# A change to a kernel

A Trainium2 kernel in raw Bass. Each change is traced through the code before it is run; then its result is given, and at the end why.

## The inputs

From the reference program:

~~~python
kernel_name = 'mk_gnn_ffn_d1_gnn_r8_e8e657'
~~~

The reference program's inputs, by name, type and shape:

~~~text
x: float32 [1250, 768]
src: int32 [40000]
dst: int32 [40000]
L0_gnn_W1: float32 [768, 1024]
L0_gnn_a_src1: float32 [4, 256]
L0_gnn_a_dst1: float32 [4, 256]
L0_gnn_b1: float32 [1024]
L0_gnn_g1: float32 [1024]
L0_gnn_be1: float32 [1024]
L0_gnn_Wr1: float32 [768, 1024]
L0_gnn_br1: float32 [1024]
L0_gnn_W2: float32 [1024, 768]
L0_gnn_a_src2: float32 [1, 768]
L0_gnn_a_dst2: float32 [1, 768]
L0_gnn_b2: float32 [768]
L0_gnn_g2: float32 [768]
L0_gnn_be2: float32 [768]
L0_gnn_Wr2: float32 [1024, 768]
L0_gnn_br2: float32 [768]
L0_ffn_Wqk: float32 [768, 1536]
L0_ffn_bqk: float32 [1536]
L0_ffn_Wv: float32 [3, 768, 256]
L0_ffn_bv: float32 [3, 256]
L0_ffn_conv_w: float32 [256, 1, 3]
L0_ffn_conv_b: float32 [256]
L0_ffn_glob: float32 [4, 256]
L0_ffn_pos_bias: float32 [64, 64]
L0_ffn_Wg1: float32 [768, 32]
L0_ffn_bg1: float32 [32]
L0_ffn_Wg2: float32 [32, 3]
L0_ffn_bg2: float32 [3]
L0_ffn_Wp: float32 [768, 768]
L0_ffn_bp: float32 [768]
~~~

## The kernel

This version passes the check below. Parts that the changes do not touch are left out, as marked.

~~~python
import concourse.bass as bass
from concourse import mybir
from contextlib import ExitStack
FP32 = mybir.dt.float32
FP32R = mybir.dt.float32r
FP16 = mybir.dt.float16
BF16 = mybir.dt.bfloat16
I32 = mybir.dt.int32
U16 = mybir.dt.uint16
ALU = mybir.AluOpType
ACT = mybir.ActivationFunctionType
AX = mybir.AxisListType
NODES, C_IN = 1250, 768
P = 128
NB = 10
NPAD = NB * P
KT = C_IN // P
HEADS, HID = 4, 256
HC = HEADS * HID
HKT = HC // P
EDGES, EDGE_P = 40000, 125
CHUNKS = EDGES // EDGE_P
GROUP = 4
# ... lines 24 to 28 left out
ABSENT = -1.0e30
BANK = 512
class Chain:
    def __init__(self, eng, sem, links=0, turn=0):
        self.eng, self.sem, self.links, self.turn, self.n = eng, sem, links, turn, 0
    def __call__(self, instruction):
        instruction.then_inc(self.sem, 1)
        self.n += 1
        self.eng.wait_ge(self.sem, self.turn * self.links + self.n)
    def end(self):
        assert self.n == self.links, self.n
# ... lines 40 to 45 left out
                def _(pool):
                    nc.clear_and_free_semaphores(sems)
    ctx.callback(clear)
    def sb(name, shape, dt):
        return ctx.enter_context(nc.sbuf_tensor(name, shape, dt))
    def ps(name, shape, dt=FP32):
        return ctx.enter_context(nc.psum_tensor(name, shape, dt))
    def sem(name):
        sems.append(nc.alloc_semaphore(name))
        return sems[-1]
    return sb, ps, sem
def blocks_by_two(eng):
    with eng.Fori(0, NB // 2) as turn:
        for u in (0, 1):
            yield turn * 2 + u, u, turn
def x_loads(b, u):
    return (b - u) * 8 + 16
def one_ahead(eng, early, late, done=0, peel=False):
# ... lines 64 to 77 left out
class PartedWeight:
    def __init__(self, sem, name, w, buffers, parts, kt):
        self.tiles = w.rearrange("(k p) n -> k p n", p=P)
# ... lines 81 to 116 stand in the diff
        table = sb("table", [1, 3, NB], I32)
        shifted = sb("shifted", [P, NPAD + (NB - 1) * P], BF16)
# ... lines 119 to 124 stand in the diff
        sums = [ps(f"sums{u}", [P, 3 * BANK]) for u in (0, 1)]
        stored = [sem(f"stored{u}") for u in (0, 1)]
# ... lines 127 to 132 stand in the diff
            return [eng.value_load(table[0:1, i, bass.ds(b, 1)], min_val=0, max_val=m)
                    for i, m in enumerate((GROUPS - 1, GROUPS, GROUPS * (NB - 1)))]
        def first_chunk(eng, first, i):
            return nc.s_assert_within(
                eng.snap((first + i) * GROUP), 0, CHUNKS - GROUP,
                skip_runtime_bounds_check_because="the table's ends lie within the groups")
# ... lines 139 to 155 left out
        def _(pool):
            pool.iota(upward[:, :], pattern=[[1, GROUPS], [0, GROUP]], base=1, channel_multiplier=0,
                      allow_small_or_imprecise_dtypes=True).then_inc(consts, 1)
            pool.iota(downward[:, :], pattern=[[-1, GROUPS], [0, GROUP]], base=GROUPS,
# ... lines 160 to 165 stand in the diff
                               compare_op=ALU.not_equal, fill=1.0, base=0, pattern=[[-1, P]],
                               channel_multiplier=1).then_inc(ids_ready, 1)
            pool.wait_ge(span_ready, 1)
            pool.partition_all_reduce(span_all[0:EDGE_P, :], span[0:EDGE_P, :], EDGE_P,
                                      bass.bass_isa.ReduceOp.max).then_inc(span_reduced, 1)
            for weight in parted:
                weight.low(pool)
        @block.vector
        def _(dve):
# ... lines 175 to 181 stand in the diff
            for b in range(NB):
                link(dve.tensor_scalar(member[:, :], block_f[:, :], float(b), None, ALU.is_equal))
# ... lines 184 to 189 left out
            end, start, groups, total = (row[0:1, i, :] for i in range(4))
# ... lines 191 to 202 left out
            dve.wait_ge(ids_ready, 1)
            with dve.Fori(0, NB) as b:
                first, groups, before = bounds(dve, b)
                with dve.Fori(0, groups) as i:
                    turn = before + i
                    slot = dve.snap((turn % 2) * GROUP)
# ... lines 209 to 217 stand in the diff
                    last.then_inc(hot_ready, 1)
        @block.tensor
        def _(pe):
            pe.sem_inc(slots_free, 2)
            pe.wait_ge(ids_ready, 3)
            pe.wait_ge(table_ready, 1)
            for b, u, _ in blocks_by_two(pe):
                first, groups, before = bounds(pe, b)
# ... lines 226 to 230 left out
                              skip_group_check=True)
                with pe.Fori(0, groups) as i:
# ... lines 233 to 238 stand in the diff
                            last = pe.matmul(sums[u][:, n:n + w], dst_hot[0:EDGE_P, bass.ds(slot + j, 1), :],
                                             src_hot[0:EDGE_P, bass.ds(slot + j, 1), n:n + w],
                                             start=False, stop=True, skip_group_check=True)
                    last.then_inc(slots_free, 1)
        @block.scalar
        def _(act):
            act.sem_inc(sums_free, 2)
# ... lines 246 to 256 stand in the diff
    stats_ready, root_ready, passed, count = pool_sems
    parts = width // 2 if width // 2 <= BANK else BANK
# ... lines 259 to 261 left out
    split_wait(dve, passed)
    dve.bn_aggr(stats[:, 0:2], stats[:, 8:8 + 6 * n]).then_inc(stats_ready, 1)
    dve.wait_ge(root_ready, count)
    return dve.tensor_scalar(out, value, stats[:, 0:1], stats[:, 3:4], ALU.subtract, ALU.mult)
def root(nc, pool, stats, eps_half, chain):
    chain(pool.tensor_tensor(stats[:, 2:3], stats[:, 1:2], eps_half[:, 0:1], ALU.add))
    return pool.tensor_tensor(stats[:, 3:4], stats[:, 2:3], eps_half[:, 1:2], ALU.pow)
def split_products(a, b):
# ... lines 270 to 291 stand in the diff
    PARTS = [(n, min(BANK, F - n)) for n in range(0, F, BANK)]
    with ExitStack() as ctx:
        sb, ps, sem = scope(nc, ctx)
        L = f"_p{heads}"
        skip_bias = sb("skip_bias" + L, [P, F], FP32)
        att = sb("att" + L, [P, 2, F], FP32)
        xt = [sb(f"xt{L}{u}", [P, C], FP32) for u in (0, 1)]
        xT = [[sb(f"xT{part}{L}{u}", [P, kt, P], FP32R) for part in (0, 1)] for u in (0, 1)]
        stats = [sb(f"stats{L}{u}", [P, 24], FP32) for u in (0, 1)]
# ... lines 301 to 304 left out
        parted = PartedWeight(sem, "late" + L, late_skips, [t[:, :] for t in out], skips, kt) if late_skips is not None else None
        ps_t = ps("ps_t" + L, [P, 2 * BANK])
# ... lines 307 to 316 left out
        x_in, res_in, skip_out = ([sem(f"{n}{L}{u}") for u in (0, 1)] for n in ("x_in", "res_in", "skip_out"))
        block = ctx.enter_context(nc.Block())
# ... lines 319 to 321 left out
        def _(sp):
            for b, u, _ in blocks_by_two(sp):
                sp.wait_ge(x_free, b + 1)
                sp.dma_start(xt[u][:, :], rows_of(x, b)).then_inc(x_in[u], 16)
        @block.gpsimd
        def _(pool):
# ... lines 328 to 333 left out
            if normalized:
                for b, u, _ in blocks_by_two(pool):
                    chain = Chain(pool, pool_order, 1, b)
# ... lines 337 to 339 left out
            if residual is not None:
                for b, u, _ in blocks_by_two(pool):
                    pool.wait_ge(skip_out[u], x_loads(b, u))
                    pool.dma_start(out[u][:, :], rows_of(residual, b)).then_inc(res_in[u], 16)
                    pool.wait_ge(res_in[u], x_loads(b, u))
                    pool.tensor_tensor(out[u][:, :], out[u][:, :], skip_bias[:, :], ALU.add).then_inc(biased, 1)
        @block.vector
        def _(dve):
# ... lines 348 to 361 stand in the diff
                                  xT[u][0][:, :, :], ALU.subtract).then_inc(xT_moved, 1)
            def finish(b, u):
# ... lines 364 to 376 left out
                if len(xl) == 2:
                    dve.wait_ge(low_kept, b + 1)
                    dve.tensor_tensor(xl[1][:, bass.ds(b, 1), :], ps_w[:, 0:F].unsqueeze(1),
                                      xl[0][:, bass.ds(b, 1), :], ALU.subtract).then_inc(product_free, 1)
                dve.wait_ge(skipped, b + 1)
                if residual is None:
                    dve.wait_ge(skip_out[u], x_loads(b, u))
                    dve.tensor_tensor(out[u][:, :], ps_s[:, 0:F], skip_bias[:, :], ALU.add).then_inc(skip_free, 1)
# ... lines 385 to 396 stand in the diff
            act.sem_inc(product_free, 1)
            act.sem_inc(skip_free, 1)
            act.sem_inc(row_free, 1)
            def move_xT(b, u):
                act.wait_ge(turned, b + 3)
                act.activation(xT[u][0][:, :, :], ps_t[:, 0:C].rearrange("p (k c) -> p k c", k=kt), ACT.Copy).then_inc(high_moved, 1)
# ... lines 403 to 420 left out
        def _(pe):
            pe.sem_inc(turned, 2)
            def transposes(b, u):
                if normalized:
                    pe.wait_ge(xn_ready, b + 1)
                else:
                    pe.wait_ge(x_in[u], x_loads(b, u))
                pe.wait_ge(xT_moved, b + 1)
                for k in range(kt):
                    last = pe.transpose(ps_t[:, k * P:(k + 1) * P], xt[u][:, k * P:(k + 1) * P], ident[:, :])
                last.then_inc(turned, 1)
                pe.wait_ge(turned, b + 3)
                pe.sem_inc(x_free, 1)
            def products(b, u):
                pe.wait_ge(xT_moved, b + 2)
                for to, of, free, done in ((ps_w, weights, product_free, product), (ps_s, skips, skip_free, skipped)):
# ... lines 437 to 445 left out
                    last.then_inc(done, 1)
# ... lines 447 to 449 left out
                          start=True, stop=True).then_inc(row_ready, 1)
# ... lines 451 to 457 stand in the diff
    PER_UNIT = -(-width // BANK)
    PER_BANK = max(1, BANK // width)
    SPLIT = len(xl) == 2
    def staged(eng, steps):
        longest = max(lag for lag, _ in steps)
        def tick(turn, j, first=-longest, end=UNITS):
# ... lines 464 to 468 left out
        for turn in range(peeled):
# ... lines 470 to 482 left out
    with ExitStack() as ctx:
        sb, ps, sem = scope(nc, ctx)
        L = f"_{heads}"
# ... lines 486 to 492 stand in the diff
        weight = [sb(f"weight{L}{u}", [P, NPAD], FP32) for u in (0, 1)]
        weight_T = [[sb(f"weight_T{part}{L}{u}", [P, NB, P], FP32R if SPLIT else FP32)
# ... lines 495 to 499 left out
        stats = [sb(f"stats{L}{u}", [P, 24], FP32) for u in (0, 1)]
        ps_t = [ps(f"ps_t{L}{u}", [P, 3 * BANK]) for u in (0, 1)]
        ps_o = ps("ps_o" + L, [P, 2 * BANK])
        (rows_in, absent_ready, present_ready, order_max, max_ready, steep_ready, flat_ready, larger_ready,
         weight_ready, order_total, inverse_ready, turned, high_ready, T_ready, summed, sums_free, biased,
         order_stats, passed, stats_ready, pool_order, root_ready, scaled_out, gained, shifted_out, h_free,
         h_ready) = (
            sem(n + L) for n in (
# ... lines 508 to 510 left out
                "stats_ready", "pool_order", "root_ready", "scaled_out", "gained", "shifted_out", "h_free",
                "h_ready"))
# ... lines 513 to 523 stand in the diff
                sp.wait_ge(h_free, b + 1)
# ... lines 525 to 536 stand in the diff
        def _(pool):
            pool.wait_ge(rows_in, 48)
            def finish(b, u, then_bias):
                chain = Chain(pool, pool_order, 3, b)
                pool.wait_ge(stats_ready, b + 1)
                chain(root(nc, pool, stats[u], eps_half, chain))
                chain(pool.tensor_tensor(stats[u][:, 4:5], stats[u][:, 0:1], stats[u][:, 3:4], ALU.mult))
                chain.end()
                pool.tensor_tensor(stats[u][:, 5:6], stats[u][:, 4:5], eps_half[:, 2:3], ALU.mult).then_inc(root_ready, 1)
                pool.wait_ge(scaled_out, b + 1)
                pool.tensor_tensor(h[u][:, :], h[u][:, :], gain_row, ALU.mult).then_inc(gained, 1)
                pool.wait_ge(gained, b + 1)
                pool.tensor_tensor(h[u][:, :], h[u][:, :], shift_row, ALU.add).then_inc(shifted_out, 1)
                then_bias()
# ... lines 551 to 554 left out
            with pool.Fori(0, NB // 2 - 1) as turn:
# ... lines 556 to 581 stand in the diff
                c = cols[j % 2]
                dve.wait_ge(present_ready, unit + 1)
                link = Chain(dve, order_max, 2, unit)
# ... lines 585 to 613 left out
            def low_part(b, head, unit, j):
                u = j % 2
                dve.wait_ge(high_ready, unit + 1)
                dve.tensor_tensor(weight_T[u][1][:, :, :], ps_t[u][:, 0:NPAD].rearrange("p (s d) -> p s d", d=P),
                                  weight_T[u][0][:, :, :], ALU.subtract).then_inc(T_ready, 1)
# ... lines 619 to 651 left out
        def _(act):
# ... lines 653 to 657 left out
            def exponentials(b, head, unit, j):
                u = j % 2
                act.wait_ge(max_ready, unit + 1)
# ... lines 661 to 666 stand in the diff
                act.wait_ge(turned, unit + 3)
                act.activation(weight_T[u][0][:, :, :], ps_t[u][:, 0:NPAD].rearrange("p (s d) -> p s d", d=P),
                               ACT.Copy).then_inc(high_ready if SPLIT else T_ready, 1)
            def take(b, head, unit, j):
                bu = j // heads % 2
                for i, bank in enumerate(banks_done(head)):
# ... lines 673 to 678 left out
                    for n in range(at, end, min(width, end - at)):
                        wide = min(width, end - at)
                        unit_at = j - head + n // width
                        last = act.activation(h[bu][:, n:n + wide], ps_o[:, n:n + wide], ACT.Identity,
                                              scale=inverse[:, unit_at:unit_at + 1])
                    last.then_inc(sums_free, 1)
            def store(b, head, unit, j):
                if head != heads - 1:
                    return
                bu = j // heads % 2
                act.wait_ge(h_ready, b + 1)
                act.dma_start(rows_of(out, b), h[bu][:, :]).then_inc(h_out[bu], 16)
            def scale(b, head, unit, j):
                if head != heads - 1:
                    return
                bu = j // heads % 2
                act.wait_ge(root_ready, b + 1)
                act.activation(h[bu][:, :], h[bu][:, :], ACT.Identity, scale=stats[bu][:, 3:4],
                               bias=stats[bu][:, 5:6]).then_inc(scaled_out, 1)
# ... lines 698 to 704 stand in the diff
        def _(pe):
            pe.sem_inc(turned, 2)
            pe.sem_inc(summed, 2 * PER_UNIT)
            def turn_weights(b, head, unit, j):
                u = j % 2
                pe.wait_ge(weight_ready, unit + 3)
# ... lines 711 to 730 left out
class ThirdsOfWeights:
    def __init__(self, sem, name, buffers, parts):
        self.buffers, self.parts = buffers, parts
        self.loaded = [sem(f"{name}_loaded{u}") for u in (0, 1)]
        self.high_done, self.split = sem(name + "_high_done"), sem(name + "_split")
    def start(self, sp):
        sp.sem_inc(self.split, 2)
    def load(self, sp, turn, sources, first=0):
        for g in range(first, first + len(sources)):
            sp.wait_ge(self.split, turn * 3 + (2, 1, 3)[g])
            sp.dma_start(self.buffers[g % 2], sources[g - first]).then_inc(self.loaded[g % 2], 16)
    def high(self, act, turn, g):
        act.wait_ge(self.loaded[g % 2], 16 * (turn + 1 if g == 1 else turn * 2 + 1 + g // 2))
        act.activation(self.parts[0][:, g, :, :], self.buffers[g % 2], ACT.Copy).then_inc(self.high_done, 1)
    def low(self, pool, turn):
        for g in range(3):
            pool.wait_ge(self.high_done, turn * 3 + g + 1)
            pool.tensor_tensor(self.parts[1][:, g, :, :], self.buffers[g % 2], self.parts[0][:, g, :, :],
                               ALU.subtract).then_inc(self.split, 1)
    def wait(self, eng, turn):
        eng.wait_ge(self.split, turn * 3 + 5)
def expert_weights(wqk, wv, e):
    qk = wqk.rearrange("(k p) (g e c) -> g p k e c", p=P, g=2, e=EXPERTS)
# ... lines 754 to 764 stand in the diff
        gate_w2 = sb("gate_w2", [GATE, EXPERTS], FP32)
        gate_b2 = sb("gate_b2", [P, 1, EXPERTS], FP32)
        hidden = sb("gate_hidden", [GATE, NPAD], FP32)
# ... lines 768 to 787 stand in the diff
            pool.wait_ge(cleared, 1)
            pool.dma_start(gate_w1[:, :, 0:GATE], w1.rearrange("(k p) n -> p k n", p=P)).then_inc(gates_in, 16)
# ... lines 790 to 862 stand in the diff
                                 gate_w2[:, :], start=True, stop=True)
            last.then_inc(logits_done, 1)
        @block.scalar
        def _(act):
            act.sem_inc(moved, 2)
            thirds.start(act)
# ... lines 869 to 878 stand in the diff
            act.activation(hidden[:, :], ps_h[0:GATE, 0:NPAD], ACT.Relu, bias=gate_b1[:, :]).then_inc(hidden_ready, 1)
            thirds.load(act, 0, expert_weights(wqk, wv, 0)[2:3], first=2)
# ... lines 881 to 906 left out
def run_experts(nc, xnT, wqk, bqk, wv, bv, conv_w, conv_b, w_out, w, buffers, gate, share, ident, y):
    CT = HD // P
# ... lines 909 to 912 left out
        sb, ps, sem = scope(nc, ctx)
# ... lines 914 to 917 left out
        raw = sb("raw_q", [P, CT, NODES + 2], FP32)
# ... lines 919 to 937 left out
        block = ctx.enter_context(nc.Block())
        @block.sync
        def _(sp):
            sp.dma_start(qk_bias[:, :, :, :], bqk.rearrange("(g e c p) -> p g e c", g=2, e=EXPERTS, c=CT, p=P),
                         allow_slow_non_contiguous=True).then_inc(loaded, 16)
            sp.dma_start(v_bias[:, :, :].rearrange("p e c -> p (e c)"), bv.rearrange("e c -> (e c)").partition_broadcast(P)).then_inc(loaded, 16)
            sp.dma_start(taps[:, 0, :, :], conv_w.rearrange("(c p) o t -> p c (o t)", p=P)).then_inc(loaded, 16)
            sp.dma_start(tap_bias[:, 0, :], conv_b.rearrange("(c p) -> p c", p=P),
                         allow_slow_non_contiguous=True).then_inc(loaded, 16)
            thirds.start(sp)
            with sp.Fori(0, EXPERTS - 1) as e:
                thirds.load(sp, e, expert_weights(wqk, wv, e + 1))
            thirds.load(sp, EXPERTS - 1, [w_out.rearrange("(k p) (g c) -> g p k c", p=P, g=3)[g] for g in range(3)])
# ... lines 951 to 1114 left out
        sb, ps, sem = scope(nc, ctx)
# ... lines 1116 to 1118 left out
        xt = [sb(f"xt_o{u}", [P, C_IN], FP32) for u in (0, 1)]
        out_t = [sb(f"out_t{u}", [P, C_IN], FP32) for u in (0, 1)]
        ps_t, ps_o = ps("ps_t_o", [P, 2 * BANK]), [ps(f"ps_o_o{u}", [P, 2 * BANK]) for u in (0, 1)]
        loaded, y_ready, turned, high_moved, moved, product, taken, out_ready = (
            sem(n + "_o") for n in ("loaded", "y_ready", "turned", "high_moved", "moved", "product", "taken",
                                    "out_ready"))
        x_in, stored = ([sem(f"{n}_o{u}") for u in (0, 1)] for n in ("x_in", "stored"))
        block = ctx.enter_context(nc.Block())
# ... lines 1127 to 1129 left out
        def _(sp):
            sp.dma_start(bias_row[:, :], bias.partition_broadcast(P)).then_inc(loaded, 16)
            for u in (0, 1):
                sp.sem_inc(stored[u], 16)
            for b, u, _ in blocks_by_two(sp):
                sp.wait_ge(out_ready, b + 1)
                sp.dma_start(xt[u][:, :], rows_of(x, b)).then_inc(x_in[u], 16)
        @block.gpsimd
        def _(pool):
            for b, u, _ in blocks_by_two(pool):
                pool.wait_ge(turned, b + 1)
                pool.tensor_copy(yt[u][:, :], y[:, bass.ds(b, 1), :].rearrange("p b c -> p (b c)")).then_inc(y_ready, 1)
# ... lines 1142 to 1144 left out
            def transposes(b, u):
                pe.wait_ge(y_ready, b + 1)
                pe.wait_ge(moved, b + 1)
                for k in range(KT):
                    last = pe.transpose(ps_t[:, k * P:(k + 1) * P], yt[u][:, k * P:(k + 1) * P], ident[:, :])
                last.then_inc(turned, 1)
# ... lines 1151 to 1179 left out
            def low_part(b, u):
                dve.wait_ge(high_moved, b + 1)
                dve.tensor_tensor(yT[u][1][:, :, :], ps_t[:, 0:C_IN].rearrange("p (k c) -> p k c", k=KT),
                                  yT[u][0][:, :, :], ALU.subtract).then_inc(moved, 1)
# ... lines 1184 to 1191 left out
def gnn_then_experts(nc, x, src, dst, W1, a_src1, a_dst1, b1, g1, be1, Wr1, br1, W2, a_src2, a_dst2, b2, g2, be2,
# ... lines 1193 to 1196 left out
    skip1, h1, skip2, x2 = (blocks(nc.dram_tensor(name, [NPAD, c], FP32).ap()) for name, c in (
        ("skip1", HC), ("h1", HC), ("skip2", C_IN), ("x2", C_IN)))
    with ExitStack() as ctx:
        sb, _, sem = scope(nc, ctx)
        ident, ones, eps_half = sb("ident", [P, P], FP32), sb("ones", [P, P], FP32), sb("eps_half", [P, 3], FP32)
        cleared = sem("cleared")
        with nc.Block() as block:
            @block.gpsimd
            def _(pool):
                pool.memset(ident[:, :], 0.0).then_inc(cleared, 1)
                pool.memset(ones[:, :], 1.0)
                pool.memset(eps_half[:, 0:1], LN_EPS)
                pool.memset(eps_half[:, 1:2], -0.5)
                pool.memset(eps_half[:, 2:3], -1.0)
                pool.wait_ge(cleared, 1)
                pool.affine_select(out=ident[:, :], in_=ident[:, :], compare_op=ALU.not_equal, fill=1.0, base=0,
                                   pattern=[[-1, P]], channel_multiplier=1)
        counts = nc.dram_tensor("counts", [NB, P, NPAD], U16).ap()
        with ExitStack() as graph:
            g_sb, _, _ = scope(nc, graph)
            shared = [g_sb(f"weight_{part}", [P, KT * HC], FP32R) for part in ("high", "low")]
            for (layer, kt, heads, width, feats, residual, w, a_src, a_dst, bias, gain, shift, w_skip, b_skip, skip,
# ... lines 1219 to 1221 left out
                F = heads * width
                weights = [t[:, :].rearrange("p (k n) -> p k n", k=kt) for t in shared]
                with ExitStack() as one:
                    l_sb, _, _ = scope(nc, one)
                    xl = ([l_sb("xl1", [P, NB, F], FP32)] if layer == 1 else
                          [l_sb(f"xl2_{part}", [P, NB, F], FP32R) for part in ("high", "low")])
                    src_row = l_sb(f"src_row{layer}", [P, heads, NPAD], FP32)
                    dst_col = l_sb(f"dst_col{layer}", [P, NB, heads], FP32)
                    with ExitStack() as skip_weights:
                        s_sb, _, _ = scope(nc, skip_weights)
                        skips = [s_sb(f"skips{layer}_{part}", [P, kt, F], FP32R) for part in ("high", "low")]
# ... lines 1233 to 1245 stand in the diff
        share = sb("share", [P, EXPERTS, NB], FP32)
        y = sb("y", [P, NB, C_IN], FP32)
# ... lines 1248 to 1254 stand in the diff
    "W1", "a_src1", "a_dst1", "b1", "g1", "be1", "Wr1", "br1", "W2", "a_src2", "a_dst2", "b2", "g2", "be2", "Wr2",
    "br2")] + ["L0_ffn_" + n for n in ("Wqk", "bqk", "Wv", "bv", "conv_w", "conv_b", "Wg1", "bg1", "Wg2", "bg2",
# ... lines 1257 to 1275 left out
~~~

## The check

Each version is built for the chip and then run in the instruction-level simulator with its race detector on. The run must end, and the outputs must be finite and agree with the reference within bounds. A version can fail by a data race, a semaphore race, a deadlock, NaN or inf, wrong values, a read of memory that it has not written, or a refusal by the build. The simulator fills memory that was never written with NaN and refuses most reads of bytes that still belong to an earlier tile. The race detector takes semaphore waits and drains, with what follows from them, as order. Queue order serves between TensorE's matmuls and transposes, except in the row-tile case below; on another engine it does not order a compute instruction's write after an earlier compute instruction's read, whatever the distance. It also counts as data races, when nothing orders them, two engines on one PSUM bank and 32-partition quadrant, reads included; two matmuls from different row tiles of one tiling mode into one bank and quadrant; and two Pool instructions in which different Q7 cores both read or both write the same 16 partitions, the cores being counted from each operand's start partition. A wait on an engine's compute instruction covers its earlier compute instructions. Most reads of SBUF or PSUM bytes last written under another tensor's name are refused, padding included.

## Change 1, to the kernel above

~~~diff
--- before.py
+++ after.py
@@ -81,36 +81,39 @@
         self.buffers, self.parts, self.kt = buffers, parts, kt
         self.loaded = [sem(f"{name}_loaded{u}") for u in (0, 1)]
         self.high_done, self.split = sem(name + "_high_done"), sem(name + "_split")
-    def each(self, eng):
+    def each(self, eng, step):
         with eng.Fori(0, self.kt // 2) as turn:
             for u in (0, 1):
-                yield turn * 2 + u, u
+                step(eng, turn * 2 + u, u)
+    def load_tile(self, eng, k, u):
+        eng.wait_ge(self.split, k + 1)
+        eng.dma_start(self.buffers[u], self.tiles[bass.ds(k, 1), :, :].rearrange("k p n -> (k p) n")
+                      ).then_inc(self.loaded[u], 16)
+    def high_tile(self, act, k, u):
+        act.wait_ge(self.loaded[u], x_loads(k, u))
+        act.activation(self.parts[0][:, bass.ds(k, 1), :], self.buffers[u].unsqueeze(1), ACT.Copy
+                       ).then_inc(self.high_done, 1)
+    def low_tile(self, eng, k, u):
+        eng.wait_ge(self.high_done, k + 1)
+        eng.tensor_tensor(self.parts[1][:, bass.ds(k, 1), :], self.buffers[u].unsqueeze(1),
+                          self.parts[0][:, bass.ds(k, 1), :], ALU.subtract).then_inc(self.split, 1)
     def load(self, eng):
         eng.sem_inc(self.split, 2)
-        for k, u in self.each(eng):
-            eng.wait_ge(self.split, k + 1)
-            eng.dma_start(self.buffers[u], self.tiles[bass.ds(k, 1), :, :].rearrange("k p n -> (k p) n")
-                          ).then_inc(self.loaded[u], 16)
+        self.each(eng, self.load_tile)
     def high(self, act):
-        for k, u in self.each(act):
-            act.wait_ge(self.loaded[u], x_loads(k, u))
-            act.activation(self.parts[0][:, bass.ds(k, 1), :], self.buffers[u].unsqueeze(1), ACT.Copy
-                           ).then_inc(self.high_done, 1)
+        self.each(act, self.high_tile)
     def low(self, eng):
-        for k, u in self.each(eng):
-            eng.wait_ge(self.high_done, k + 1)
-            eng.tensor_tensor(self.parts[1][:, bass.ds(k, 1), :], self.buffers[u].unsqueeze(1),
-                              self.parts[0][:, bass.ds(k, 1), :], ALU.subtract).then_inc(self.split, 1)
+        self.each(eng, self.low_tile)
     def wait(self, pe):
         pe.wait_ge(self.split, self.kt + 2)
 def count_edges(nc, src, dst, counts, weights, buffers):
     with ExitStack() as ctx:
         sb, ps, sem = scope(nc, ctx)
         src_i, dst_i = sb("src_i", [EDGE_P, CHUNKS], I32), sb("dst_i", [EDGE_P, CHUNKS], I32)
-        src_f, dst_f = sb("src_f", [EDGE_P, CHUNKS], FP32), sb("dst_f", [EDGE_P, CHUNKS], FP32)
-        block_i, block_f = sb("block_i", [EDGE_P, CHUNKS], I32), sb("block_f", [EDGE_P, CHUNKS], FP32)
-        upward, downward = sb("upward", [EDGE_P, CHUNKS], FP32), sb("downward", [EDGE_P, CHUNKS], FP32)
-        member, masked = sb("member", [EDGE_P, CHUNKS], FP32), sb("masked", [EDGE_P, CHUNKS], FP32)
+        src_f = sb("src_f", [EDGE_P, CHUNKS], FP32)
+        block_i, block_f = sb("block_i", [EDGE_P, CHUNKS], I32), sb("block_f", [EDGE_P, CHUNKS], BF16)
+        upward, downward = sb("upward", [EDGE_P, CHUNKS], BF16), sb("downward", [EDGE_P, CHUNKS], BF16)
+        member, masked = sb("member", [EDGE_P, CHUNKS], BF16), sb("masked", [EDGE_P, CHUNKS], BF16)
         node_ids = sb("node_ids", [P, NPAD], FP16)
         span, span_all = sb("span", [P, 2 * NB], FP32), sb("span_all", [P, 2 * NB], FP32)
         row = sb("row", [1, 4, NB], FP32)
@@ -119,6 +122,8 @@
         AT = (NB - 1) * P
         src_hot = sb("src_hot", [P, 2 * GROUP, NPAD], BF16)
         dst_hot = sb("dst_hot", [P, 2 * GROUP, P], BF16)
+        minus_dst, one = sb("minus_dst", [EDGE_P, CHUNKS], FP32), sb("one", [P, 1], FP32)
+        distance = sb("distance", [P, 2 * GROUP, P], BF16)
         count_t = [sb(f"count_t{u}", [P, NPAD], U16) for u in (0, 1)]
         parted = [PartedWeight(sem, f"weight{i}", w, buffers, parts, w.shape[0] // P)
                   for i, (w, parts) in enumerate(weights)]
@@ -127,6 +132,7 @@
         edges_in, consts, ids_ready = sem("edges_in"), sem("consts"), sem("ids_ready")
         span_ready, span_reduced, table_ready = sem("span_ready"), sem("span_reduced"), sem("table_ready")
         hot_ready, slots_free = sem("hot_ready"), sem("slots_free")
+        distance_ready, dst_ready, minus_ready = sem("distance_ready"), sem("dst_ready"), sem("minus_ready")
         sums_free, order = sem("sums_free"), sem("order0")
         block = ctx.enter_context(nc.Block())
         def bounds(eng, b):
@@ -160,6 +166,7 @@
                       channel_multiplier=0, allow_small_or_imprecise_dtypes=True).then_inc(consts, 1)
             pool.iota(node_ids[:, :], pattern=[[1, NPAD]], base=0, channel_multiplier=0,
                       allow_small_or_imprecise_dtypes=True).then_inc(ids_ready, 1)
+            pool.memset(one[:, :], 1.0)
             pool.memset(shifted[:, :], 0.0).then_inc(ids_ready, 1)
             pool.wait_ge(ids_ready, 2)
             pool.affine_select(out=shifted[:, AT:AT + P], in_=shifted[:, AT:AT + P],
@@ -175,7 +182,7 @@
             link = Chain(dve, order)
             dve.wait_ge(edges_in, 32)
             link(dve.tensor_copy(src_f[:, :], src_i[:, :]))
-            link(dve.tensor_copy(dst_f[:, :], dst_i[:, :]))
+            dve.tensor_scalar(minus_dst[:, :], dst_i[:, :], -1.0, None, ALU.mult).then_inc(minus_ready, 1)
             link(dve.tensor_single_scalar(block_i[:, :], dst_i[:, :], 7, ALU.arith_shift_right))
             link(dve.tensor_copy(block_f[:, :], block_i[:, :]))
             dve.wait_ge(consts, 2)
@@ -209,9 +216,6 @@
                     chunk = first_chunk(dve, first, i)
                     dve.wait_ge(slots_free, turn + 1)
                     for j in range(GROUP):
-                        dve.tensor_scalar(
-                            dst_hot[0:EDGE_P, bass.ds(slot + j, 1), :], node_ids[0:EDGE_P, bass.ds(b * P, P)],
-                            dst_f[:, bass.ds(chunk + j, 1)], None, ALU.is_equal)
                         last = dve.tensor_scalar(
                             src_hot[0:EDGE_P, bass.ds(slot + j, 1), :], node_ids[0:EDGE_P, :],
                             src_f[:, bass.ds(chunk + j, 1)], None, ALU.is_equal)
@@ -233,6 +237,7 @@
                     turn = before + i
                     slot = pe.snap((turn % 2) * GROUP)
                     pe.wait_ge(hot_ready, turn + 1)
+                    pe.wait_ge(dst_ready, turn + 1)
                     for j in range(GROUP):
                         for n in range(0, NPAD, BANK):
                             w = min(BANK, NPAD - n)
@@ -246,11 +251,29 @@
             for weight in parted:
                 weight.high(act)
             act.wait_ge(table_ready, 1)
-            for b, u, _ in blocks_by_two(act):
+            act.wait_ge(minus_ready, 1)
+            act.wait_ge(ids_ready, 3)
+            def destinations(b, u):
+                first, groups, before = bounds(act, b)
+                with act.Fori(0, groups) as i:
+                    turn = before + i
+                    slot = act.snap((turn % 2) * GROUP)
+                    chunk = first_chunk(act, first, i)
+                    act.wait_ge(slots_free, turn + 1)
+                    for j in range(GROUP):
+                        last = act.activation(
+                            distance[0:EDGE_P, bass.ds(slot + j, 1), :], node_ids[0:EDGE_P, bass.ds(b * P, P)].unsqueeze(1),
+                            ACT.Square, bias=minus_dst[:, bass.ds(chunk + j, 1)])
+                    last.then_inc(distance_ready, 1)
+                    act.wait_ge(distance_ready, turn + 1)
+                    act.activation(dst_hot[0:EDGE_P, bass.ds(slot, GROUP), :], distance[0:EDGE_P, bass.ds(slot, GROUP), :],
+                                   ACT.Relu, bias=one[0:EDGE_P, :], scale=-1.0).then_inc(dst_ready, 1)
+            def take(b, u):
                 first, groups, before = bounds(act, b)
                 act.wait_ge(slots_free, before + groups + 2)
                 act.wait_ge(stored[u], x_loads(b, u))
                 act.activation(count_t[u][:, :], sums[u][:, 0:NPAD], ACT.Copy).then_inc(sums_free, 1)
+            one_ahead(act, destinations, take)
 def split_wait(eng, passed):
     eng.sem_inc(passed, 1)
 def normalize(nc, dve, pool_sems, link, value, stats, out, width):
@@ -270,22 +293,6 @@
     if len(a) == 1:
         return [(a[0], b[0])]
     return [(a[0], b[0]), (a[0], b[1]), (a[1], b[0])]
-def split_weight(nc, w, parts):
-    with ExitStack() as ctx:
-        sb, ps, sem = scope(nc, ctx)
-        raw_w = [sb(f"raw{u}", [P, w.shape[1]], FP32) for u in (0, 1)]
-        parted = PartedWeight(sem, "alone", w, [t[:, :] for t in raw_w], parts, w.shape[0] // P)
-        block = ctx.enter_context(nc.Block())
-        @block.sync
-        def _(sp):
-            parted.load(sp)
-            parted.wait(sp)
-        @block.scalar
-        def _(act):
-            parted.high(act)
-        @block.vector
-        def _(dve):
-            parted.low(dve)
 def project(nc, kt, heads, width, normalized, x, residual, weights, skips, late_skips, b_skip, a_src, a_dst, ident,
             ones, eps_half, xl, src_row, dst_col, skip):
     F, C = heads * width, kt * P
@@ -348,14 +355,13 @@
             if normalized:
                 dve.sem_inc(x_free, 2)
             dve.wait_ge(rows_in, 48)
-            def prepare(b, u):
+            def norm(b, u):
                 if normalized:
                     link = Chain(dve, order, 2, b)
                     dve.wait_ge(x_in[u], x_loads(b, u))
                     normalize(nc, dve, (stats_ready, root_ready, passed, b + 1), link, xt[u][:, :], stats[u],
                               xt[u][:, :], C).then_inc(xn_ready, 1)
                     link.end()
-                low_part(b, u)
             def low_part(b, u):
                 dve.wait_ge(high_moved, b + 1)
                 dve.tensor_tensor(xT[u][1][:, :, :], ps_t[:, 0:C].rearrange("p (k c) -> p k c", k=kt),
@@ -385,12 +391,20 @@
                 else:
                     dve.wait_ge(biased, b + 1)
                     dve.tensor_tensor(out[u][:, :], ps_s[:, 0:F], out[u][:, :], ALU.add).then_inc(skip_free, 1)
+            norm(0, 0)
+            norm(1, 1)
+            low_part(0, 0)
             if parted:
-                prepare(0, 0)
                 parted.low(dve)
-                one_ahead(dve, prepare, finish, done=1)
-            else:
-                one_ahead(dve, prepare, finish)
+            with dve.Fori(0, NB // 2 - 1) as turn:
+                for u in (0, 1):
+                    b = turn * 2 + u
+                    low_part(b + 1, 1 - u)
+                    norm(b + 2, u)
+                    finish(b, u)
+            low_part(NB - 1, 1)
+            finish(NB - 2, 0)
+            finish(NB - 1, 1)
         @block.scalar
         def _(act):
             act.sem_inc(xT_moved, 1)
@@ -451,7 +465,8 @@
             if not normalized:
                 pe.sem_inc(x_free, 2)
             one_ahead(pe, transposes, products, peel=True)
-def attend(nc, heads, width, relu, counts, xl, src_row, dst_col, bias, gain, shift, eps_half, ident, skip, out):
+def attend(nc, heads, width, relu, counts, xl, src_row, dst_col, bias, gain, shift, eps_half, ident, skip, out,
+           next_weight=None, next_parts=None):
     UNITS = 2 * heads
     F = heads * width
     BANKS = -(-F // BANK)
@@ -486,7 +501,7 @@
         rows = sb("rows" + L, [P, 3, F], FP32)
         bias_row, gain_row, shift_row = (rows[:, i, :] for i in range(3))
         edge_t = [sb(f"edge_t{L}{u}", [P, NPAD], U16) for u in (0, 1)]
-        absent = [sb(f"absent{L}{u}", [P, NPAD], FP32) for u in range(min(2, heads))]
+        absent = sb("absent" + L, [P, NPAD], FP32)
         present = [sb(f"present{L}{u}", [P, NPAD], FP32) for u in (0, 1)]
         steep = [sb(f"steep{L}{u}", [P, NPAD], FP32) for u in (0, 1)]
         flat = [sb(f"flat{L}{u}", [P, NPAD], FP32) for u in (0, 1)]
@@ -513,11 +528,14 @@
         skip_in = [sem(f"skip_in{L}{u}") for u in (0, 1)]
         h_out = [sem(f"h_out{L}{u}") for u in (0, 1)]
         edges_in = [sem(f"edges_in{L}{u}") for u in (0, 1)]
+        parted = None
+        if next_weight is not None:
+            assert next_weight.shape[0] // P == NB - 2
+            raw_w = [sb(f"raw_w{u}", [P, next_weight.shape[1]], FP32)[:, :] for u in (0, 1)]
+            parted = PartedWeight(sem, "next_weight", next_weight, raw_w, next_parts, NB - 2)
         block = ctx.enter_context(nc.Block())
         @block.sync
         def _(sp):
-            for i, r in enumerate((bias, gain, shift)):
-                sp.dma_start(rows[:, i, :], r.partition_broadcast(P)).then_inc(rows_in, 16)
             def load_edges(b, u):
                 sp.dma_start(edge_t[u][:, :], rows_of(counts, b)).then_inc(edges_in[u], 16)
             def load_skip(b, u):
@@ -525,12 +543,18 @@
                 sp.dma_start(skip_t[u][:, :], rows_of(skip, b)).then_inc(skip_in[u], 16)
             for b in (0, 1):
                 load_edges(b, b)
+            for i, r in enumerate((bias, gain, shift)):
+                sp.dma_start(rows[:, i, :], r.partition_broadcast(P)).then_inc(rows_in, 16)
+            if parted:
+                sp.sem_inc(parted.split, 2)
             with sp.Fori(1, NB // 2) as turn:
                 for u in (0, 1):
                     b = turn * 2 + u
                     sp.wait_ge(weight_ready, (b - 1) * heads + 2)
                     load_edges(b, u)
                     load_skip(b - 2, u)
+                    if parted:
+                        parted.load_tile(sp, b - 2, u)
             for b in (NB - 2, NB - 1):
                 load_skip(b, b % 2)
         @block.gpsimd
@@ -556,26 +580,26 @@
                 for u in (0, 1):
                     b = turn * 2 + u
                     finish(b, u, lambda: add_bias(b + 1, 1 - u))
+                    if parted:
+                        parted.low_tile(pool, b, u)
             finish(NB - 2, 0, lambda: add_bias(NB - 1, 1))
             finish(NB - 1, 1, lambda: None)
         @block.vector
         def _(dve):
             dve.sem_inc(h_free, 2)
             dve.sem_inc(flat_ready, 2)
-            dve.wait_ge(rows_in, 48)
             def term(b, head):
                 return dst_col[:, bass.ds(b, 1), head:head + 1].rearrange("p b h -> p (b h)")
             def largest(b, head, unit, j):
                 u, bu, c = j % 2, j // heads % 2, cols[j % 2]
-                no_edge = absent[bu % len(absent)]
                 if head == 0:
                     dve.wait_ge(edges_in[bu], x_loads(b, bu))
-                    dve.tensor_scalar(no_edge[:, :], edge_t[bu][:, :], 0.0, ABSENT, ALU.is_equal, ALU.mult).then_inc(absent_ready, 1)
+                    dve.tensor_scalar(absent[:, :], edge_t[bu][:, :], 0.0, ABSENT, ALU.is_equal, ALU.mult).then_inc(absent_ready, 1)
                     dve.wait_ge(absent_ready, b + 1)
                     split_wait(dve, passed)
                 dve.wait_ge(flat_ready, unit + 1)
                 split_wait(dve, passed)
-                dve.tensor_tensor_reduce(out=present[u][:, :], in0=src_row[:, head, :], in1=no_edge[:, :],
+                dve.tensor_tensor_reduce(out=present[u][:, :], in0=src_row[:, head, :], in1=absent[:, :],
                                          scale=1.0, scalar=2 * ABSENT, op0=ALU.add, op1=ALU.max,
                                          accum_out=c[:, 0:1]).then_inc(present_ready, 1)
             def biases(b, head, unit, j):
@@ -661,6 +685,9 @@
                 act.activation(steep[u][:, :], present[u][:, :], ACT.Exp, bias=cols[u][:, 3:4]).then_inc(steep_ready, 1)
                 act.wait_ge(weight_ready, unit + 1)
                 act.activation(flat[u][:, :], present[u][:, :], ACT.Exp, bias=cols[u][:, 4:5], scale=SLOPE).then_inc(flat_ready, 1)
+            def high_weight(b, head, unit, j):
+                if parted and head == 1 and not isinstance(b, int):
+                    parted.high_tile(act, b - 2, j // heads % 2)
             def move_T(b, head, unit, j):
                 u = j % 2
                 act.wait_ge(summed, unit * PER_UNIT + PER_UNIT)
@@ -698,7 +725,8 @@
             if heads == 1:
                 staged(act, [(4, scale), (0, exponentials), (1, move_T), (4, store), (2, take)])
             else:
-                staged(act, [(3, move_T), (6, scale), (0, exponentials), (4, take), (7, store)])
+                staged(act, [(3, move_T), (6, scale), (0, exponentials), (4, take), (7, store),
+                             (0, high_weight)])
             for u in (0, 1):
                 act.wait_ge(h_out[u], 16 * (NB // 2 + 1))
         @block.tensor
@@ -754,11 +782,10 @@
     v = wv.rearrange("e (k p) c -> p k e c", p=P)
     return [t.rearrange("p k e c -> p k (e c)") for t in (
         qk[0, :, :, bass.ds(e, 1), :], qk[1, :, :, bass.ds(e, 1), :], v[:, :, bass.ds(e, 1), :])]
-def turn_tokens(nc, x, ident, eps_half, xnT, wqk, wv, w_parts, buffers, w1, b1, w2, b2, logits):
+def turn_tokens(nc, x, xt, ident, eps_half, xnT, wqk, wv, w_parts, buffers, w1, b1, w2, b2, logits):
     with ExitStack() as ctx:
         sb, ps, sem = scope(nc, ctx)
-        xt = [sb(f"xt_n{u}", [P, C_IN], FP32) for u in (0, 1)]
-        stats = [sb(f"stats_n{u}", [P, 24], FP32) for u in (0, 1)]
+        stats = sb("stats_n", [P, NB, 24], FP32)
         gate_w1 = sb("gate_w1", [P, KT, P], FP32)
         gate_parts = [sb(f"gate_w1_{part}", [P, KT, P], FP32R) for part in ("high", "low")]
         gate_b1 = sb("gate_b1", [GATE, 1], FP32)
@@ -768,20 +795,19 @@
         ps_t = [ps(f"ps_t_n{u}", [P, 2 * BANK]) for u in (0, 1)]
         ps_h = ps("ps_hidden", [P, 3 * BANK])
         ps_g = ps("ps_gate", [P, BANK])
-        (x_free, stats_ready, root_ready, pool_order, xn_ready, turned, high_moved, moved, order, passed,
+        (stats_ready, mean_scaled, root_ready, pool_order, xn_ready, turned, high_moved, moved, order,
          cleared, gates_in, gate_high, gate_split, hidden_done, hidden_ready, logits_done) = (
             sem(n + "_n") for n in (
-                "x_free", "stats_ready", "root_ready", "pool_order", "xn_ready", "turned", "high_moved",
-                "moved", "order", "passed", "cleared", "gates_in", "gate_high", "gate_split",
-                "hidden_done", "hidden_ready", "logits_done"))
-        x_in = [sem(f"x_in_n{u}") for u in (0, 1)]
+                "stats_ready", "mean_scaled", "root_ready", "pool_order", "xn_ready", "turned", "high_moved",
+                "moved", "order", "cleared", "gates_in", "gate_high", "gate_split", "hidden_done",
+                "hidden_ready", "logits_done"))
+        x_in = [sem(f"x_in_n{b}") for b in range(NB)]
         thirds = ThirdsOfWeights(sem, "first", buffers, w_parts)
         block = ctx.enter_context(nc.Block())
         @block.sync
         def _(sp):
-            for b, u, _ in blocks_by_two(sp):
-                sp.wait_ge(x_free, b + 1)
-                sp.dma_start(xt[u][:, :], x[bass.ds(b, 1), :, :].rearrange("b p c -> (b p) c")).then_inc(x_in[u], 16)
+            for b in range(NB):
+                sp.dma_start(xt[:, b, :], x[b, :, :]).then_inc(x_in[b], 16)
         @block.gpsimd
         def _(pool):
             pool.memset(gate_w1[:, :, :], 0.0).then_inc(cleared, 1)
@@ -790,73 +816,63 @@
             pool.dma_start(gate_b1[:, :], b1.unsqueeze(1)).then_inc(gates_in, 16)
             pool.dma_start(gate_w2[:, :], w2).then_inc(gates_in, 16)
             pool.dma_start(gate_b2[:, 0, :], b2.partition_broadcast(P)).then_inc(gates_in, 16)
-            for b, u, _ in blocks_by_two(pool):
-                chain = Chain(pool, pool_order, 1, b)
+            for b in range(NB):
+                chain = Chain(pool, pool_order, 2, b)
                 pool.wait_ge(stats_ready, b + 1)
-                root(nc, pool, stats[u], eps_half, chain).then_inc(root_ready, 1)
+                chain(root(nc, pool, stats[:, b, :], eps_half, chain))
                 chain.end()
+                pool.tensor_tensor(stats[:, b, 4:5], stats[:, b, 0:1], stats[:, b, 3:4], ALU.mult).then_inc(mean_scaled, 1)
+                pool.wait_ge(mean_scaled, b + 1)
+                pool.tensor_tensor(stats[:, b, 5:6], stats[:, b, 4:5], eps_half[:, 2:3], ALU.mult).then_inc(root_ready, 1)
             thirds.low(pool, 0)
         @block.vector
         def _(dve):
-            dve.sem_inc(x_free, 2)
-            def statistics(b, u):
-                dve.wait_ge(x_in[u], x_loads(b, u))
+            def statistics(b):
+                dve.wait_ge(x_in[b], 16)
                 for i in (0, 1):
-                    last = dve.bn_stats(stats[u][:, 8 + 6 * i:14 + 6 * i], xt[u][:, i * C_IN // 2:(i + 1) * C_IN // 2])
+                    last = dve.bn_stats(stats[:, b, 8 + 6 * i:14 + 6 * i], xt[:, b, i * C_IN // 2:(i + 1) * C_IN // 2])
                 last.then_inc(order, 1)
                 dve.wait_ge(order, b + 1)
-                split_wait(dve, passed)
-                dve.bn_aggr(stats[u][:, 0:2], stats[u][:, 8:20]).then_inc(stats_ready, 1)
-            def shift(b, u):
-                dve.wait_ge(root_ready, b + 1)
-                dve.tensor_scalar(xt[u][:, :], xt[u][:, :], stats[u][:, 0:1], stats[u][:, 3:4],
-                                  ALU.subtract, ALU.mult).then_inc(xn_ready, 1)
-            def low_part(b, u):
+                dve.bn_aggr(stats[:, b, 0:2], stats[:, b, 8:20]).then_inc(stats_ready, 1)
+            def low_part(b):
                 dve.wait_ge(high_moved, b + 1)
-                dve.tensor_tensor(xnT[1][:, :, bass.ds(b * P, P)], ps_t[u][:, 0:C_IN].rearrange("p (k c) -> p k c", k=KT),
-                                  xnT[0][:, :, bass.ds(b * P, P)], ALU.subtract).then_inc(moved, 1)
-            def gate_low():
-                dve.wait_ge(gate_high, 1)
-                dve.tensor_tensor(gate_parts[1][:, :, :], gate_w1[:, :, :], gate_parts[0][:, :, :],
-                                  ALU.subtract).then_inc(gate_split, 1)
-            statistics(0, 0)
-            shift(0, 0)
-            gate_low()
-            statistics(1, 1)
-            with dve.Fori(0, NB // 2 - 1) as turn:
-                for u in (0, 1):
-                    b = turn * 2 + u
-                    shift(b + 1, 1 - u)
-                    low_part(b, u)
-                    statistics(b + 2, u)
-            shift(NB - 1, 1)
-            low_part(NB - 2, 0)
-            low_part(NB - 1, 1)
+                dve.tensor_tensor(xnT[1][:, :, b * P:(b + 1) * P], ps_t[b % 2][:, 0:C_IN].rearrange("p (k c) -> p k c", k=KT),
+                                  xnT[0][:, :, b * P:(b + 1) * P], ALU.subtract).then_inc(moved, 1)
+            for b in range(3):
+                statistics(b)
+            dve.wait_ge(gate_high, 1)
+            dve.tensor_tensor(gate_parts[1][:, :, :], gate_w1[:, :, :], gate_parts[0][:, :, :],
+                              ALU.subtract).then_inc(gate_split, 1)
+            for b in range(NB):
+                low_part(b)
+                if b + 3 < NB:
+                    statistics(b + 3)
             dve.wait_ge(logits_done, 1)
             dve.tensor_tensor(logits[:, :, :], ps_g[:, 0:NB * EXPERTS].rearrange("p (b e) -> p b e", b=NB),
                               gate_b2[:, :, :].broadcast_to([P, NB, EXPERTS]), ALU.add)
         @block.tensor
         def _(pe):
             pe.sem_inc(turned, 2)
-            def transposes(b, u):
+            def transposes(b):
                 pe.wait_ge(xn_ready, b + 1)
                 pe.wait_ge(moved, b + 1)
                 for k in range(KT):
-                    last = pe.transpose(ps_t[u][:, k * P:(k + 1) * P], xt[u][:, k * P:(k + 1) * P], ident[:, :])
+                    last = pe.transpose(ps_t[b % 2][:, k * P:(k + 1) * P], xt[:, b, k * P:(k + 1) * P], ident[:, :])
                 last.then_inc(turned, 1)
-                pe.wait_ge(turned, b + 3)
-                pe.sem_inc(x_free, 1)
-            def gate_hidden(b, u):
+            def gate_hidden(b):
                 pe.wait_ge(moved, b + 3)
                 pairs = split_products(gate_parts, xnT)
                 for k in range(KT):
                     for i, (left, right) in enumerate(pairs):
-                        last = pe.matmul(ps_h[:, bass.ds(b * P, P)], left[:, k, :], right[:, k, bass.ds(b * P, P)],
+                        last = pe.matmul(ps_h[:, b * P:(b + 1) * P], left[:, k, :], right[:, k, b * P:(b + 1) * P],
                                          start=(k == 0 and i == 0), stop=(k == KT - 1 and i == len(pairs) - 1))
                 last.then_inc(hidden_done, 1)
-            transposes(0, 0)
+            transposes(0)
             pe.wait_ge(gate_split, 1)
-            one_ahead(pe, transposes, gate_hidden, done=1)
+            for b in range(1, NB):
+                transposes(b)
+                gate_hidden(b - 1)
+            gate_hidden(NB - 1)
             pe.wait_ge(hidden_ready, 1)
             for b in range(NB):
                 last = pe.matmul(ps_g[:, b * EXPERTS:(b + 1) * EXPERTS], hidden[:, b * P:(b + 1) * P],
@@ -869,10 +885,19 @@
             thirds.load(act, 0, expert_weights(wqk, wv, 0)[0:2])
             act.wait_ge(gates_in, 64)
             act.activation(gate_parts[0][:, :, :], gate_w1[:, :, :], ACT.Copy).then_inc(gate_high, 1)
-            for b, u, _ in blocks_by_two(act):
+            def shift(b):
+                act.wait_ge(root_ready, b + 1)
+                act.activation(xt[:, b, :], xt[:, b, :], ACT.Identity, scale=stats[:, b, 3:4],
+                               bias=stats[:, b, 5:6]).then_inc(xn_ready, 1)
+            def high_part(b):
                 act.wait_ge(turned, b + 3)
-                act.activation(xnT[0][:, :, bass.ds(b * P, P)], ps_t[u][:, 0:C_IN].rearrange("p (k c) -> p k c", k=KT),
+                act.activation(xnT[0][:, :, b * P:(b + 1) * P], ps_t[b % 2][:, 0:C_IN].rearrange("p (k c) -> p k c", k=KT),
                                ACT.Copy).then_inc(high_moved, 1)
+            shift(0)
+            for b in range(NB):
+                if b + 1 < NB:
+                    shift(b + 1)
+                high_part(b)
             for g in (0, 1):
                 thirds.high(act, 0, g)
             act.wait_ge(hidden_done, NB)
@@ -1233,13 +1258,12 @@
                         if layer == 1:
                             count_edges(nc, src, dst, counts, [(w, weights), (w_skip, skips)],
                                         [xl[0][:, u, :] for u in (0, 1)])
-                        else:
-                            split_weight(nc, w, weights)
                         project(nc, kt, heads, width, layer == 1, feats, residual, weights, skips,
                                 None if layer == 1 else w_skip, b_skip, a_src, a_dst, ident, ones, eps_half,
                                 xl, src_row, dst_col, skip)
+                    following = (W2, [t[:, :].rearrange("p (k n) -> p k n", k=HKT) for t in shared]) if layer == 1 else ()
                     attend(nc, heads, width, layer == 1, counts, xl, src_row, dst_col, bias, gain, shift,
-                           eps_half, ident, skip, result)
+                           eps_half, ident, skip, result, *following)
         xnT = [sb(f"xnT_{part}", [P, KT, NPAD], FP32R) for part in ("high", "low")]
         w_parts = [sb(f"w_expert_{part}", [P, 3, KT, HD], FP32R) for part in ("high", "low")]
         gate = sb("gate", [P, NB, EXPERTS], FP32)
@@ -1248,7 +1272,7 @@
         with ExitStack() as experts:
             e_sb, _, _ = scope(nc, experts)
             buffers = [e_sb(f"w_raw{u}", [P, KT, HD], FP32)[:, :, :] for u in (0, 1)]
-            turn_tokens(nc, x2, ident, eps_half, xnT, Wqk, Wv, w_parts, buffers, Wg1, bg1, Wg2, bg2, gate)
+            turn_tokens(nc, x2, y, ident, eps_half, xnT, Wqk, Wv, w_parts, buffers, Wg1, bg1, Wg2, bg2, gate)
             run_experts(nc, xnT, Wqk, bqk, Wv, bv, conv_w, conv_b, Wp, w_parts, buffers, gate, share, ident, y)
         project_out(nc, y, w_parts, bp, x2, ident, out)
 _INS = (["x", "src", "dst"] + ["L0_gnn_" + n for n in (
~~~

### Trace

1. Hunks in order.
- `PartedWeight`: its loop bodies become `load_tile`, `high_tile` and `low_tile`.
- `count_edges`: `dst_f` goes. `block_f`, `upward`, `downward`, `member` and `masked` become BF16. `minus_dst`, `one`, `distance` and three semaphores arrive. `dst_hot` moves from VectorE to ScalarE, and PE waits `dst_ready`.
- `split_weight` goes.
- `project`: `prepare` is split into `norm` and `low_part`, with a hand-written loop.
- `attend`: one `absent`, `rows` loaded later, DVE's `rows_in` wait gone, and W2 split inside layer 1.
- `turn_tokens`: `y` serves as `xt`, loops are unrolled, the shift moves to ScalarE, and `stats` is per block.
- Callers follow.

2. PartedWeight. `each` calls `step(eng, turn*2+u, u)` with the same waits and increments as before. This is a refactor only.

3. BF16 values. `block_f` holds 0..9, and the iotas reach GROUPS = 320/4 = 80. BF16 holds integers up to 256 exactly, so `masked` = member × upward is exact. The reductions are in left-out lines. `dst_f` has no printed reader left.

4. One-hot by Square and Relu. `node_ids` up to 1279 is exact in FP16, and bias is −dst in FP32. An equal id gives 0, and any other gives at least 1, still at least 1 after BF16 rounding. Relu(1 − d) then gives 1 or 0. The bias covers 125 partitions, as does `distance[0:EDGE_P]`. The operands lie in SBUF, legal for ScalarE.

5. Who writes those operands first? `minus_dst` carries `minus_ready`, which ACT awaits. `one` is a Pool memset before the `shifted` memset, and ACT awaits `ids_ready` 3, which covers it. `distance` is written by four Squares, and the last increments `distance_ready`; ACT waits turn+1 before Relu.

6. Is reuse of `distance` and `dst_hot` ordered? Turn 0 uses slots 0..3, turn 1 slots 4..7, turn 2 slots 0..3 again. ACT at turn 2 waits `slots_free` 3, which is 2 plus PE's turn 0. PE's turn 0 waited `dst_ready` 1, the Relu of turn 0. So Square 2 follows Relu 0, and Relu 2 follows the matmuls of turn 0. The same holds at any turn t.

7. Can ACT's lookahead deadlock? The order is destinations(0), destinations(1), take(0), destinations(2), take(1). PE in block b can need only take(b−2), since `sums_free` starts at 2, and that is issued before destinations(b). Its exact wait and the body of `one_ahead` are left out. `take(b)` waits `before + groups + 2`, which PE reaches at the end of block b. ACT's earlier `high` loops depend on Pool's `low`, which waits `span_ready` from DVE, and that needs nothing from ACT.

8. `project`, layer 1. DVE runs norm 0, norm 1, low 0, then per b: low b+1, norm b+2, finish b. norm(2) waits the third load, gated by `x_free` 3, that is PE transposes(0), which waited `xn_ready` 1. So rewriting `xt[0]` and `stats[0]` follows the old readers. low_part(b+1) still comes after finish(b−1), whose `skipped` wait covers PE's reads of `xT`. Last trip b=7: low 8, norm 9, finish 7; then low 9, finish 8, finish 9. Each runs once. transposes(b+1) needs low(b), issued before low(b+1). In layer 2 norm is empty, and `parted.low` still follows low_part(0).

9. `attend`, W2 tiles. SP b=2..9 loads k=0..7 with u=k%2. k=0 waits split 1; k=2 waits 3, which is low(0); k=7 waits 8, which is low(5). ACT at head 1 of b calls `high_tile(b-2)`: loads 16,16,32,32... match `x_loads`. The longest lag is 7 of 8 units, so one peeled turn would give symbolic b for 2..9; the peel count is left out. Pool low(k) runs for k=0..7. `shared` is [P, 6144] per part, equal to 8 × 768, and layer 1's PE reads ended in the earlier block.

10. Could low(k) hold Pool in a cycle? Pool's finish(k) needs scale(k) at ACT tick 4k+3+6 = 4k+9. high(k) is at tick 4(k+2)+1 = 4k+9, later in the same tick. Between them stand an exponential, a take and the store slot. Store(k) is at 4k+10, and store(k−1) at 4k+6 needs finish(k−1), before low(k−1). `add_bias(k+1)` sits inside finish(k). Nothing printed in that tick needs Pool work after low(k). SP's load(k) needs low(k−2), long done. No cycle appears.

11. Single `absent` with four heads. The write at block b+1 head 0 follows the reduce of unit 4b+3 on the same VectorE, and queue order does not serve. What wait orders it? `biases` waits `present_ready, unit + 1`. If it runs at lag 0 after `largest`, the read of unit 4b+3 has completed before the next unit. Layer 2 already used one buffer under that scheme with one head. DVE's `staged` list for four heads is left out, so this is the weakest closed point. `absent_ready` b+1 still counts once per block.

12. `rows_in` gone from DVE: printed uses of `gain_row` and `shift_row` are on Pool, which keeps its wait of 48. The use of `bias_row` is left out, with Pool's `add_bias` the evident place.

13. Space in layer 1's attend, bytes per partition. `shared` 49152, ident/ones/eps about 1056, `xl1` 40960, `src_row` 20480, `dst_col` 160, `rows` 12288, `edge_t` 5120, `absent` 5120, present/steep/flat/weight 40960, `weight_T` 10240, `skip_t` and `h` (taken as 8192 each) 16384, `stats` 192, `raw_w` 6144. The sum is 208256. The Trainium skill's SBUF page gives about 208 KiB usable, 212992. About 4.7 KB remains for the small columns. `count_edges` shrinks: −4480, +1280, +2048, plus `one`.

14. `turn_tokens`. Each of ten loads has its own semaphore at 16. Pool: chain waits 2b+1 and 2b+2, then `mean_scaled` b+1, then columns 4 and 5 give −mean·r. ACT's in-place shift waits `root_ready`, which follows bn_stats through `order` and `stats_ready`. Shift is x·r − mean·r, the right value.

15. Its pipeline. ACT: shift 0, shift 1, high 0, shift 2, high 1. DVE: stats 0..2, low 0, stats 3, low 1. transposes(b) waits moved b+1, that is low(b−2), freeing `ps_t[b%2]`. shift(b+1) needs stats(b+1), issued after low(b−2), which needs only high(b−2). gate_hidden(9) waits moved 12 = 2+10. No cycle. `split_wait` is dropped before bn_aggr, but the wait on `order` stays, so the data order stands. Its other purpose is not shown.

16. `y` as `xt`: written by DMA under its own name, used, then reused by `run_experts` after the block. `x[b, :, :]` matches the 3-D view.

17. No printed line yields a fault. The riskiest access is the rewrite of the single `absent`, closed by `dve.wait_ge(present_ready, unit + 1)` if the unseen stage order is as supposed. Next come the dropped `split_wait` and the narrow SBUF margin. The forecast is a pass, with a data race on `absent` as the main alternative.

Verdict before the run: it passes the check (chance of passing: 77 in 100).

### Result

The version passed the check.

## Why change 1 passed

A near version failed with a semaphore race:

~~~text
SemaphoreRace: SP (I-5983) waits for semaphore $117 x_in_n >= 16, which can be met by SP (I-5980) (incremented it to 16) and also by SP (I-5981) (incremented it to 32): on hardware the wait may pass after either.
~~~

From that version to this one:

~~~diff
--- before.py
+++ after.py
@@ -802,5 +802,5 @@
                 "moved", "order", "cleared", "gates_in", "gate_high", "gate_split", "hidden_done",
                 "hidden_ready", "logits_done"))
-        x_in = sem("x_in_n")
+        x_in = [sem(f"x_in_n{b}") for b in range(NB)]
         thirds = ThirdsOfWeights(sem, "first", buffers, w_parts)
         block = ctx.enter_context(nc.Block())
@@ -808,7 +808,5 @@
         def _(sp):
             for b in range(NB):
-                if b > 1:
-                    sp.wait_ge(x_in, 16 * (b - 1))
-                sp.dma_start(xt[:, b, :], x[b, :, :]).then_inc(x_in, 16)
+                sp.dma_start(xt[:, b, :], x[b, :, :]).then_inc(x_in[b], 16)
         @block.gpsimd
         def _(pool):
@@ -831,5 +829,5 @@
         def _(dve):
             def statistics(b):
-                dve.wait_ge(x_in, 16 * (b + 1))
+                dve.wait_ge(x_in[b], 16)
                 for i in (0, 1):
                     last = dve.bn_stats(stats[:, b, 8 + 6 * i:14 + 6 * i], xt[:, b, i * C_IN // 2:(i + 1) * C_IN // 2])
~~~

The easiest place to break is the load of ten token blocks in `turn_tokens`. The change removes the pacing by `x_free`: SP now issues `sp.dma_start(xt[:, b, :], x[b, :, :])` for all ten blocks with no wait between them. Several loads are therefore in flight at once. `x_in = [sem(f"x_in_n{b}") for b in range(NB)]` gives each its own count, so `dve.wait_ge(x_in[b], 16)` can be met only by the full increment of load b.

The near version let all loads share `x_in` and had SP wait `16 * (b - 1)`. At b = 2 that wait was for 16, with loads 0 and 1 both issued. The message says this: I-5983 waits for `x_in_n >= 16`, which I-5980 or I-5981 can meet. I-5980 and I-5981 are likely loads 0 and 1. Pacing by that wait identified neither load.

The rule is in the message and in the Trainium skill's page on DMA: two DMAs in flight must not share a semaphore on which a wait asks for less than both their increments, since the engines of one fill the count of the other.

Downstream, `statistics` precedes Pool's `root_ready`, ACT's in-place `shift`, then PE's `xn_ready` wait, and each block keeps its own slice of `xt` and `stats`. Nothing reloads a slice, so no free count is needed. The near version on a chip: not run.

The trace in hindsight. The forecast was right. Steps 14 and 15 decided it: ten loads with "its own semaphore at 16", and a pipeline in `turn_tokens` with no cycle. Step 14 stated the protecting fact but did not say that a shared count would be ambiguous. The byte sum 208256 in step 13 recounts, as do moved 12 and split 8.

Steps 3, 7, 9, 11 and 12 rested partly on left-out lines, and step 13 took the sizes of `skip_t` and `h` as a guess. For the check, the pass settles the doubts about the single `absent`, the dropped `split_wait` before `bn_aggr`, the `rows_in` wait and the space. It settles none of the first three for the chip.

To carry over. When a change replaces paced loads by loads issued all at once, check for every wait on a DMA semaphore that only one set of increments can reach its value; with several loads in flight and a wait that needs fewer than all of them, give each its own semaphore.
